# A change to a kernel

A Trainium2 kernel in raw Bass. Each change is traced through the code before it is run; then its result is given, and at the end why.

## The inputs

From the reference program:

~~~python
kernel_name = 'mk_cond_resid_d4_seqx_r8_2f5918'
~~~

The reference program's inputs, by name, type and shape:

~~~text
x: float32 [32, 32, 256]
itok_Bx257_0_4111: int32 [32, 257]
itok_B_37_3939: int32 [32]
itok_B_1_198: int32 [32]
itok_B_0_7: int32 [32]
fside_8xS_0: float32 [8, 32]
L0_cond_Wq: float32 [256, 256]
L0_cond_Wk: float32 [128, 256]
L0_cond_Wv: float32 [128, 256]
L0_cond_Wo: float32 [256, 256]
L0_cond_q_norm_scale: float32 [32]
L0_cond_k_norm_scale: float32 [32]
L0_cond_k_blocks: float32 [4112, 4, 16, 32]
L0_cond_v_blocks: float32 [4112, 4, 16, 32]
L1_cond_weights: float32 [200, 32, 32]
L2_cond_weights: float32 [8, 32, 32]
L3_cond_Wg: float32 [256, 1024]
L3_cond_Wu: float32 [256, 1024]
L3_cond_Wd: float32 [1024, 256]
L3_cond_Ag: float32 [8, 256, 16]
L3_cond_Bg: float32 [8, 16, 1024]
L3_cond_Au: float32 [8, 256, 16]
L3_cond_Bu: float32 [8, 16, 1024]
L3_cond_Ad: float32 [8, 1024, 16]
L3_cond_Bd: float32 [8, 16, 256]
~~~

## The kernel

This version passes the check below. Parts that the changes do not touch are left out, as marked.

~~~python
from contextlib import ExitStack
import concourse.bass as bass
import numpy as np
from concourse import mybir
F32 = mybir.dt.float32
F16 = mybir.dt.float16
F32R = mybir.dt.float32r
I32 = mybir.dt.int32
ALU = mybir.AluOpType
ACT = mybir.ActivationFunctionType
AX = mybir.AxisListType
P = 128
B, T, D = 32, 32, 256
H, G, HD = 8, 4, 32
GS = H // G
HALF = HD // 2
BLOCK, WINDOW = 16, 128
NBLK = 257
CACHE_BLOCKS = 16 * NBLK
GB = P // T
NG = B // GB
NPAIR = NG // 2
KD = D // P
SPAN = WINDOW + T
OLD = 9
SLOTS = 11
WIDTH = SLOTS * BLOCK
BT = 8
NT = B // BT
BK = BT * OLD
BP = BT * SLOTS
BACK = WINDOW // BLOCK
WS = 3
NW = B * WS
KV = 2 * G * HD
KH = G * HD
BELEMS = G * BLOCK * HD
NEW_ROWS = B * T
TILE_ROWS = BK * BLOCK
TILE_AT = np.array([0, TILE_ROWS + B * T])
FF = 1024
NF = FF // P
NR = 128
RANK = 16
SCALE = 256.0 ** -0.5
EPS = 1e-6
THETA = 10000.0
BIG = 2.0 ** 100
TWO_PI = 2.0 * np.pi
PI_PARTS = (6.28125, 0.0019350051879882812, 3.019915981956753e-07)
MAGIC = 1.5 * 2.0 ** 23
PAIR_TOK = 2 * P
def layout(fields):
    at, where = 0, {}
    for name, n in fields:
        where[name] = (at, at + n)
        at += n
    return where, at
# ... lines 59 to 62 left out
C32, C32_N = layout([("tile", NT), ("eighth", BT), ("spread_writer", NW), ("four", NG), ("eye32", B),
                     ("spread_four", P), ("group", GB * NG), ("own", WIDTH)])
def tables():
    p = np.arange(P)
    a = np.zeros((P, C128_N), np.float32)
    def put(arr, where, name, v):
        lo, hi = where[name]
        arr[:, lo:hi] = v
# ... lines 71 to 80 left out
    half = np.arange(HALF, dtype=np.float32) / np.float32(HALF)
# ... lines 82 to 96 left out
    g = np.arange(GB * NG)[None, :]
    put(c, C32, "group", s == (g % NG) * GB + g // NG)
    j, o = np.arange(WIDTH)[None, :] // BLOCK, np.arange(WIDTH)[None, :] % BLOCK
    put(c, C32, "own", (np.minimum(j, OLD - 1) * BT + s % BT) * BLOCK + o + TILE_AT[s // BT % 2])
    return a, b, c
FFN_PIECES = (["lora", "adapt"] + [f"{k}{f}" for f in range(NF) for k in ("gate", "up")]
              + ["down00", "down01", "down10", "down11", "down_lora0", "down_lora1", "tail0", "tail1", "tail2"])
STAGES = ["kt", "exp0", "exp1", "norm0", "norm1", "scores", "den", "pt0", "pt1", "pv", "wo", "mix", "xt", "xf"]
LOOP_ORDER = (
# ... lines 106 to 111 left out
START_PE = [("kt", 0), ("scores", 0), ("first", 0), ("kt", 1), ("prod", 0), ("pt0", 0), ("scores", 1), ("pt1", 0),
            ("pv", 0), ("wo", 0), ("pt0", 1), ("mix", 0), ("pt1", 1), ("xt", 0), ("pv", 1), ("wo", 1), ("mix", 1), ("xt", 1)]
START_ACT = [("kt", 0), ("exp0", 0), ("exp1", 0), ("prod", 0), ("pt0", 0), ("high", "a"), ("exp0", 1), ("pv", 0), ("exp1", 1),
             ("pt0", 1), ("mix", 0), ("high", "g0"), ("xf", 0), ("pv", 1), ("high", "b0"), ("mix", 1), ("xf", 1),
             ("high", "u0"), ("high", "b1")]
START_DVE = [("mask", 0), ("mask", 1), ("kt", 0), ("scores", 0), ("first", 0), ("norm0", 0), ("kt", 1), ("norm1", 0),
             ("scores", 1), ("pt1", 0), ("low", "a"), ("norm0", 1), ("wo", 0), ("norm1", 1), ("pt1", 1),
             ("xf", 0), ("low", "g0"), ("wo", 1), ("low", "b0"), ("xf", 1), ("low", "u0")]
START_POOL = [("gather", 0), ("gather", 1), ("load", 2)]
FIRST_ORDER = (
    [("use", "a"), "lora", "adapt", ("mask", 0), ("low", "b1"), ("use", "g0"), "gate0", ("kt", 0), ("use", "u0"),
     ("use", "b1"), "up0",
     ("scores", 0), ("mask", 1), "gate1", ("first", 1), "up1", ("den", 0), ("prod", 1), "gate2", "up2",
     ("pt0", 0), ("pt1", 0), ("split", "g1"), "gate3", ("pv", 0), ("split", "u1"), "up3", ("wo", 0), ("use", "g1"), "gate4",
     ("mix", 0),
     ("gather", 0), ("load", 3), ("use", "u1"), "up4", ("split", "d0"), "gate5", "up5", ("kt", 1), ("split", "d1"),
# ... lines 128 to 131 left out
def pair_is_first(order):
    return order in (START_PE, START_ACT, START_DVE)
SPLITS = ("a", "g0", "b0", "u0", "b1", "g1", "u1", "d0", "d1", "ad", "bd")
SUMS = 6
KHALF = NG // 2
VK_BANKS = (1, 2, 3, 4)
Q_BANKS = (5, 6, 1, 2)
QT_BANKS = (3, 4, 5, 6)
MIX_BANKS = ((1, 1), (0, 2))
SMALL = {"slots": (0, 0, NT), "writer": (0, 4, 8), "later": (0, 8, 24), "pos": (7, 0, NG), "lens": (7, 32, 64), "subj": (6, 64, 96),
         "scale": (6, 96, 224), "rows": (0, 224, 224 + WIDTH), "place": (0, 400, 400 + B + NG), "bias": (0, 440, 448),
         "qscale": (0, 448, 512)}
def build(nc, x, table, lens, cond, subj, side, Wq, Wk, Wv, Wo, qs, ks, kb, vb, w1, w2,
          Wg, Wu, Wd, Ag, Bg, Au, Bu, Ad, Bd, c128, c96, c32, out):
    ctx = ExitStack()
    with ctx:
        def sb(name, shape, dt=F32):
            return ctx.enter_context(nc.sbuf_tensor(name, shape, dt))
        def share(*layers):
            sizes, made = [], []
            for layer in layers:
                with ExitStack() as inner:
                    made.append([inner.enter_context(nc.sbuf_tensor(name, shape, dt)) for name, shape, dt in layer])
                sizes.append(sum(-(-int(np.prod(shape[1:])) * (2 if dt == F16 else 4) // 32) * 8
                                 for _, shape, dt in layer))
            sb(f"place_of_{layers[0][0][0]}", [P, max(sizes)])
            return made
        def sem(name):
            return ctx.enter_context(nc.semaphore(name))
        table_rows = nc.dram_tensor("table_rows", (2 * TILE_ROWS + NEW_ROWS, KV), F32, kind="Internal").ap()
        mix_rows = nc.dram_tensor("mix_rows", (2, B, T * T), F32, kind="Internal").ap()
        k128 = sb("k128", [P, C128_N])
        k96 = sb("k96", [NW, C96_N])
        k32 = sb("k32", [B, C32_N])
        ones = sb("ones", [P, P])
        primer = sb("primer", [P, 3])
        def c1(name):
            return k128[:, C128[name][0]:C128[name][1]]
        def c9(name):
            return k96[:, C96[name][0]:C96[name][1]]
        def c3(name):
            return k32[:, C32[name][0]:C32[name][1]]
        ident = c1("ident")
# ... lines 175 to 196 left out
        lower, upper = slice(0, FF // 2), slice(FF // 2, FF)
        def thirds(t, c, k=slice(None)):
            return tuple(x[:, k, c] if k != slice(None) else x[:, c] for x in t)
        gu, bb, dd = (gu_raw, gu_high, gu_low), (b_raw, b_high, b_low), (d_raw, d_high, d_low)
        gate_k, up_k, half_d = slice(0, KD), slice(KD, 2 * KD), NF * D // 2
        WEIGHTS = {"a": thirds((a_raw, a_high, a_low), slice(0, 2 * KD * NR)),
# ... lines 203 to 214 left out
        len_i = sb("len_i", [B, 2], I32)
        len_f = sb("len_f", [B, 2])
        bits = sb("bits", [B, 12], I32)
        cond_i = sb("cond_i", [B, 1], I32)
        subj_i = sb("subj_i", [B, 1], I32)
        subj_f = sb("subj_f", [B, 1])
        blk = sb("blk", [B, SLOTS])
        own_blk = sb("own_blk", [B, SLOTS, BT])
        wblk = sb("wblk", [B, B, WS])
        four_len = sb("four_len", [B, NG])
        diag_len = sb("diag_len", [B, B])
# ... lines 226 to 248 left out
        blk_i = sb("blk_i", [BP, NT], I32)
        wblk_f = sb("wblk_f", [NW, 1])
        k_raw = early[:, 0:BELEMS]
        v_raw = early[:, BELEMS:2 * BELEMS]
# ... lines 253 to 262 left out
        moved_by = sb("moved_by", [B, WIDTH])
# ... lines 264 to 270 left out
        R = range(2)
# ... lines 272 to 276 left out
        mask = (sb("mask0", [P, GB, SPAN]), mask1)
# ... lines 278 to 281 left out
        def twin(n):
            return int(n == 1)
        top = [sb(f"top{r}", [P, GB * 2]) for r in R]
        ntop = [sb(f"ntop{r}", [P, GB * 2]) for r in R]
        den = [sb(f"den{r}", [P, GB * 2]) for r in R]
# ... lines 287 to 310 left out
        psum = ctx.enter_context(nc.psum_tensor("bank", [P, 8, 512], F32))
        bank = [psum[:, n, :] for n in range(8)]
        lens_in = sem("lens_in")
        k32_in = sem("k32_in")
# ... lines 315 to 329 left out
        slot_ready = sem("slot_ready")
        slot_psum = sem("slot_psum")
        pos_ready = sem("pos_ready")
        tab_in = sem("tab_in")
        blk_ready = sem("blk_ready")
        k_in = sem("k_in")
        v_in = sem("v_in")
        k_out = [sem(f"k_out{t}") for t in range(NT)]
        v_out = [sem(f"v_out{t}") for t in range(NT)]
        new_out = sem("new_out")
        xt_psum = sem("xt_psum")
        xt_ready = sem("xt_ready")
# ... lines 342 to 378 left out
        kv_in = [sem(f"kv_in{r}") for r in R]
# ... lines 380 to 426 left out
        def xf_half(t, r):
            return t[:, :].rearrange("p (k t) -> p k t", k=KD)[:, :, r * P:(r + 1) * P]
        def over(ap, axis, n):
            ap = ap.unsqueeze(axis)
            shape = list(ap.shape)
            shape[axis] = n
            return ap.broadcast_to(shape)
        LOW_BANKS, HIGH_BANKS = bank[0:4], bank[4:8]
        def turned(r, b):
            return b[1 + 2 * r][:, 0:2 * P]
        def heads(b):
            lo = 0 if b is LOW_BANKS else 4
            return psum[:, lo:lo + 4, 0:2 * T].rearrange("p s (h t) -> p s h t", h=GS)
        def small(name, rows=P):
            at = SMALL[name]
            return psum[0:rows, at[0], at[1]:at[2]]
        blk_rows = psum[0:NW, 7, 0:NT * BP]
        wblk_rows = psum[0:NW, 7, NT * BP:NT * BP + NW]
        later_writes = small("later", NW)
        FFN_BANKS = bank[4:8]
        SCORE = slice(0, 2 * SPAN)
        block = ctx.enter_context(nc.Block())
        @block.sync
        def _(sp):
            sp.dma_start(len_i[:, 0:1], lens.rearrange("(b o) -> b o", o=1)).then_inc(lens_in, 16)
            sp.dma_start(k96[:, :], c96).then_inc(k96_in, 16)
            sp.dma_start(k128[:, 0:C128["hide"][0]], c128[:, 0:C128["hide"][0]]).then_inc(k128_in, 16)
# ... lines 454 to 456 left out
            sp.dma_start(wq_raw[:, :, :], Wq.rearrange("(a p) d -> p a d", p=P)).then_inc(wq_in, 16)
            sp.dma_start(k128[:, C128["hide"][0]:], c128[:, C128["hide"][0]:]).then_inc(masks_in, 16)
            def scatter_rows(t):
                for raw, come, out_sem, at in ((k_raw, k_in, k_out, 0), (v_raw, v_in, v_out, KH)):
                    sp.wait_ge(come, 16 * (t + 1))
                    for g in range(G):
                        lo = int(TILE_AT[t % 2])
                        sp.dma_start(table_rows[lo:lo + TILE_ROWS, at + g * HD:at + (g + 1) * HD].rearrange(
                            "(p o) d -> p o d", o=BLOCK),
                            raw[:, g * BLOCK * HD:(g + 1) * BLOCK * HD].rearrange("p (o d) -> p o d", d=HD)
                        ).then_inc(out_sem[t], 16)
            def new_rows(half):
                sp.wait_ge(v_ready, 2 * half + 2)
                sp.wait_ge(k_ready, half + 1)
                lo = TILE_ROWS + half * NEW_ROWS // 2
                sp.dma_start(table_rows[lo:lo + NEW_ROWS // 2, :].rearrange("(g p) c -> p g c", p=P),
                             new_kv[:, 4 * half:4 * half + 4, :]).then_inc(new_out, 16)
            def mix_blocks():
                sp.wait_ge(mix_out, 32)
                for n, block in enumerate((first_bd, second_bd)):
                    for s in range(GB):
                        sp.dma_start(block[s * T:(s + 1) * T, :, s * T:(s + 1) * T],
                                     mix_rows[n, :, :].rearrange("(g s) (c d) -> s c g d", s=GB, d=T)[s]
                                     ).then_inc(mix_back, 16)
            def gate_up(name, src, a, c):
                sp.dma_start(gu_raw[:, a * KD:(a + 1) * KD, c], src.rearrange("(k p) f -> p k f", p=P)[:, :, c]
                             ).then_inc(w_in[name], 16)
# ... lines 484 to 494 left out
            for a, src in enumerate((Ag, Au)):
                for k in range(KD):
                    at = (a * KD + k) * NR
                    sp.dma_start(a_raw[:, at:at + NR].rearrange("p (n r) -> p n r", r=RANK),
                                 src[:, k * P:(k + 1) * P, :].rearrange("n p r -> p n r")).then_inc(w_in["a"], 16)
            gate_up("g0", Wg, 0, lower)
            sp.wait_ge(zero_set, 2)
            mix_blocks()
            for a, src in enumerate((Bg, Bu)):
                sp.dma_start(b_raw[:, a * FF:(a + 1) * FF], src.rearrange("n r f -> (n r) f")).then_inc(w_in[f"b{a}"], 16)
                if a == 0:
                    gate_up("u0", Wu, 1, lower)
            scatter_rows(1)
            gate_up("g1", Wg, 0, upper)
            gate_up("u1", Wu, 1, upper)
            def next_rows(t):
                for r in R:
                    sp.wait_ge(kv_in[r], 16 * (GB + 1) * 2)
                scatter_rows(t)
            next_rows(2)
            sp.wait_ge(mixer_psum, 2)
            for half in range(2):
                sp.dma_start(d_raw[:, half * half_d:(half + 1) * half_d].rearrange("p (k d) -> p k d", k=NF // 2),
                             Wd[half * FF // 2:(half + 1) * FF // 2, :].rearrange("(k p) f -> p k f", p=P)
                             ).then_inc(w_in[f"d{half}"], 16)
            sp.wait_ge(ssum_ready, SUMS)
            for k in range(NF):
                sp.dma_start(ad_raw[:, k * NR:(k + 1) * NR].rearrange("p (n r) -> p n r", r=RANK),
                             Ad[:, k * P:(k + 1) * P, :].rearrange("n p r -> p n r")).then_inc(w_in["ad"], 16)
            sp.dma_start(bd_raw[:, :], Bd.rearrange("n r f -> (n r) f")).then_inc(w_in["bd"], 16)
            next_rows(3)
            def store(m):
                for r in R:
                    sp.wait_ge(y_ready, 2 * m + r + 1)
                    n = 2 * m + r
                    sp.dma_start(out[GB * n:GB * n + GB, :, :].rearrange("s t d -> (s t) d"),
                                 xs[:, n, :]).then_inc(y_out, 16)
# ... lines 532 to 534 left out
        LOADS = {name: {"a": 2 * KD, "ad": NF}.get(name, 1) for name in SPLITS}
        @block.gpsimd
        def _(pool):
            pool.memset(ones[:, :], 1.0).then_inc(ones_set, 1)
            pool.memset(first_bd[:, :, :], 0.0).then_inc(zero_set, 1)
            pool.memset(second_bd[:, :, :], 0.0).then_inc(zero_set, 1)
            def load_blocks(t):
                for dst, src, seen, done in ((k_raw, kb, k_out, k_in), (v_raw, vb, v_out, v_in)):
                    if t:
                        pool.wait_ge(seen[t - 1], 16 * G)
                    pool.indirect_dma_start(dst, None, src.rearrange("n g o d -> n (g o d)"),
                                            bass.IndirectOffsetOnAxis(ap=blk_i[0:BK, t:t + 1], axis=0)).then_inc(done, 16)
            pool.wait_ge(blk_ready, 1)
            load_blocks(0)
            pool.wait_ge(cond_in, 16)
            pool.wait_ge(subj_in, 16)
            for n, (w, i) in enumerate(((w1, cond_i), (w2, subj_i))):
                pool.indirect_dma_start(mix_raw[:, n, :], None, w.rearrange("n c d -> n (c d)"),
                                        bass.IndirectOffsetOnAxis(ap=i[:, :], axis=0)).then_inc(mix_in, 16)
            pool.indirect_dma_start(side_b[:, :], None, side,
                                    bass.IndirectOffsetOnAxis(ap=subj_i[:, :], axis=0)).then_inc(side_in, 16)
            def prepare(n, r):
                t = n // 2
                pool.wait_ge(place_ready, 1)
                pool.wait_ge(k_out[t], 16 * G)
                pool.wait_ge(v_out[t], 16 * G)
                pool.wait_ge(new_out, 32)
                if t:
                    pool.wait_ge(o_psum, n - 1)
                seen = table_rows if t % 2 else table_rows[0:TILE_ROWS + NEW_ROWS, :]
                for s in range(GB):
                    pool.indirect_dma_start(far[r][:, s, :], None, seen,
                                            bass.IndirectOffsetOnAxis(ap=far_i[:, GB * n + s:GB * n + s + 1], axis=0)
                                            ).then_inc(kv_in[r], 16)
                pool.indirect_dma_start(near[r][:, :], None, seen,
                                        bass.IndirectOffsetOnAxis(ap=near_i[:, n:n + 1], axis=0)
                                        ).then_inc(kv_in[r], 16)
            def normalise(n, r):
                for half in range(2):
                    pool.wait_ge(rden_ready, 2 * n + half + 1)
                    s = slice(2 * half, 2 * half + 2)
                    v = prob[twin(n)][:, s, :, 0:P].rearrange("p s c i -> p (s c) i")
                    scale = rden[r][:, 4 * half:4 * half + 4]
                    pool.tensor_tensor(v, v, over(scale, 2, P), ALU.mult).then_inc(prob_ready, 1)
                    pool.tensor_tensor(prob_near[twin(n)][:, :, s, :].rearrange("p c s i -> p s c i"),
                                       prob[twin(n)][:, s, :, P:SPAN],
                                       over(scale.rearrange("p (s c) -> p s c", c=2), 3, T),
                                       ALU.mult).then_inc(prob_ready, 1)
            for r in R:
                prepare(r, r)
            for r in R:
                pool.wait_ge(kv_in[r], 16 * (GB + 1))
            load_blocks(1)
            def pair_steps(order, m):
                for step in order:
                    if step[0] == "load":
                        load_blocks(step[1])
                    elif step[0] == "gather":
                        if m + 2 < NPAIR:
                            prepare(2 * m + 4 + step[1], step[1])
                    elif step[0] == "den":
                        normalise(2 * m + 2 + step[1], step[1])
# ... lines 597 to 601 left out
        def _(act):
            act.dma_start(tab_i[:, :], table).then_inc(tab_in, 16)
            act.dma_start(k32[:, :], c32).then_inc(k32_in, 16)
            act.dma_start(xs[:, 0:4, :], x[0:16, :, :].rearrange("(g s) t d -> (s t) g d", s=GB)).then_inc(x_in[0], 16)
            for n, s in enumerate((ks, qs)):
                act.dma_start(scale_in_row[:, n, :], s.rearrange("(o d) -> o d", o=1)).then_inc(scale_in, 16)
            act.dma_start(subj_i[:, :], subj.rearrange("(b o) -> b o", o=1)).then_inc(subj_in, 16)
            act.dma_start(cond_i[:, :], cond.rearrange("(b o) -> b o", o=1)).then_inc(cond_in, 16)
            def take_xt(half, k):
                act.wait_ge(xt_psum, 2 * half + k + 1)
                act.copy(x_t[:, k, 4 * half:4 * half + 4, :].rearrange("p g t -> p (g t)"),
                         bank[1 + 2 * half + k][:, :]).then_inc(xt_ready, 1)
            act.wait_ge(ones_set, 1)
            act.activation(primer[:, 0:1], ones[:, 0:1], ACT.Sin)
            act.wait_ge(w_psum, 1)
            act.copy(w_vkq[:, :, 0:KV], bank[5][:, :].rearrange("p (k c) -> p k c", k=KD)).then_inc(w_ready, 1)
            for half in range(2):
                for k in range(KD):
# ... lines 620 to 623 left out
            def take_vk(i):
                act.wait_ge(vk_psum, i + 1)
                src = bank[VK_BANKS[i]][:, :].rearrange("p (t c) -> p t c", t=2)
                n = 2 * i % KHALF
                act.activation(sq[i // 2][:, n * KH:(n + 2) * KH].rearrange("p (t c) -> p t c", c=KH), src[:, :, KH:KV],
                               ACT.Square).then_inc(sq_ready, 1)
                act.copy(new_kv[:, 2 * i:2 * i + 2, KH:KV], src[:, :, 0:KH]).then_inc(v_ready, 1)
            def square_q(i):
                act.wait_ge(q_psum, i + 1)
                act.wait_ge(ssum_ready, i + 1)
                act.activation(sq[i % 2][:, :], bank[Q_BANKS[i]][:, :], ACT.Square).then_inc(sq_ready, 1)
            def root(at, lo, hi):
                act.wait_ge(meansq_ready, at)
                act.activation(rms[:, lo:hi], meansq[:, lo:hi], ACT.Sqrt).then_inc(rms_ready, 1)
            def take_qt(i):
                act.wait_ge(qt_psum, i + 1)
                src = bank[QT_BANKS[i]][:, :].rearrange("p (n s c) -> p (n s) c", n=2, s=GB)
                for c in range(2):
                    last = act.mul(q_bd[:, 2 * i:2 * i + 2, :, c, :, :].rearrange("p n s h t -> p (n s) (h t)"), src,
                                   c1("pair")[:, c:c + 1])
                last.then_inc(qt_ready, 1)
# ... lines 645 to 695 left out
            def take_high(name):
                act.wait_ge(w_in[name], 16 * LOADS[name])
                act.copy(WEIGHTS[name][1], WEIGHTS[name][0]).then_inc(high_ready, 1)
            def h_high_part(m, f):
                act.wait_ge(hf_ready, NF * m + f + 1)
                act.copy(h_high[:, f, :], hf[f % 2][:, :]).then_inc(hhigh_ready, 1)
# ... lines 702 to 738 left out
        def _(dve):
            count = [0]
            def then(ins):
                count[0] += 1
                ins.then_inc(vector_order, 1)
                dve.wait_ge(vector_order, count[0])
            dve.memset(tab_f[:, 0:BACK], 0.0)
            dve.memset(tab_f[:, BACK + NBLK:], 0.0)
            dve.wait_ge(lens_in, 16)
            for k in range(12):
                dve.tensor_scalar(bits[:, k:k + 1], len_i[:, 0:1], k, 1, ALU.logical_shift_right, ALU.bitwise_and)
            then(dve.tensor_scalar(len_i[:, 1:2], len_i[:, 0:1], BLOCK - 1, None, ALU.bitwise_and))
            then(dve.tensor_copy(len_f[:, 0:2], len_i[:, 0:2]))
            dve.wait_ge(k32_in, 16)
            dve.tensor_scalar(four_len[:, :], c3("four"), len_f[:, 0:1], None, ALU.mult)
            dve.tensor_scalar(diag_len[:, :], c3("eye32"), len_f[:, 0:1], None, ALU.mult).then_inc(pos_ready, 1)
            dve.wait_ge(tab_in, 16)
            then(dve.tensor_copy(tab_f[:, BACK:BACK + NBLK], tab_i[:, :]))
            width = SLOTS + 255
            for k in range(7, -1, -1):
                width -= 1 << k
                then(dve.copy_predicated(tab_f[:, 0:width], over(bits[:, 4 + k], 1, width),
                                         tab_f[:, 1 << k:width + (1 << k)]))
            then(dve.tensor_copy(blk[:, :], tab_f[:, 0:SLOTS]))
            dve.tensor_tensor(own_blk[:, :, :], over(blk[:, :], 2, BT), over(c3("eighth"), 1, SLOTS), ALU.mult)
            dve.tensor_tensor(wblk[:, :, :], over(blk[:, BACK:SLOTS], 1, B), over(c3("eye32"), 2, WS), ALU.mult
                              ).then_inc(slot_ready, 1)
            dve.wait_ge(slot_psum, 1)
            dve.tensor_copy(blk_i[:, :], small("slots", BP)).then_inc(blk_ready, 1)
            then(dve.tensor_copy(wblk_f[:, :], small("writer", NW)[:, 0:1]))
            dve.wait_ge(k96_in, 16)
            then(dve.tensor_tensor(wr_off[:, :], c9("wslot"), small("writer", NW)[:, 3:4], ALU.subtract))
            then(dve.tensor_scalar(wr_d[:, :], c9("off"), wr_off[:, 0:1], None, ALU.add))
# ... lines 772 to 775 left out
            dve.scalar_tensor_tensor(later_same[:, :], wblk_rows, wblk_f[:, 0:1], c9("later"), ALU.is_equal, ALU.mult
                                     ).then_inc(later_ready, 1)
            dve.wait_ge(k128_in, 16)
            dve.tensor_scalar(thresh[:, :], small("lens"), -BIG, BIG * WINDOW, ALU.mult, ALU.add)
            then(dve.scalar_tensor_tensor(angle[:, :, :], over(small("pos"), 2, HALF), c1("tok"),
                                          over(c1("freq"), 1, NG), ALU.add, ALU.mult))
# ... lines 782 to 790 left out
            then(dve.scalar_tensor_tensor(r2[:, 1, :], r2[:, 0, :], -1.0, r2[:, 0, :], ALU.mult, ALU.max))
            dve.tensor_scalar(r2[:, 1, :], r2[:, 1, :], -float(np.pi / 2), None, ALU.add).then_inc(arg_ready, 1)
            dve.tensor_tensor(blk_diag[:, :, :], over(blk[:, :], 2, B), over(c3("eye32"), 1, SLOTS), ALU.mult
                              ).then_inc(bdiag_ready, 1)
# ... lines 795 to 802 left out
            then(dve.tensor_copy(subj_f[:, :], subj_i[:, :]))
            dve.tensor_scalar(diag_subj[:, :], c3("eye32"), subj_f[:, 0:1], None, ALU.mult).then_inc(scale_ready, 1)
            dve.wait_ge(brow_psum, 1)
            dve.tensor_scalar(same[:, :, :, :].rearrange("w j t b -> w (j t b)"), blk_rows, wblk_f[:, 0:1], None,
                              ALU.is_equal).then_inc(same_ready, 1)
            def rope_table(n):
                for a, (dst, t) in enumerate(((rope_c, 1), (rope_s, 0))):
                    scale = small("scale")[:, a * 2 * HD:(a + 1) * 2 * HD].rearrange("p (n d) -> p n d", n=2)[:, n, :]
                    last = dve.tensor_tensor(dst[:, n, :, :].rearrange("p g (a f) -> p g a f", a=2),
                                             over(trig[:, t, :, :], 2, 2),
                                             over(scale.rearrange("p (a f) -> p a f", a=2), 1, NG), ALU.mult)
                then(last)
            dve.wait_ge(scale_psum, 1)
            dve.wait_ge(sin_ready, 1)
            dve.tensor_scalar(adapt[:, :], small("subj"), c1("adapter"), None, ALU.is_equal)
            rope_table(0)
            def products(dst_s, dst_c, src, n, groups, nh):
                for a in range(2):
                    mine, other = slice(a * HALF, (a + 1) * HALF), slice((1 - a) * HALF, (2 - a) * HALF)
                    dve.tensor_tensor(dst_s[:, :, :, mine], src[:, :, :, other], over(rope_s[:, n, groups, mine], 2, nh),
                                      ALU.mult)
                return dve.tensor_tensor(dst_c, src, over(rope_c[:, n, groups, :], 2, nh), ALU.mult)
            def by_head(ap, nh):
                return ap.rearrange("p t (h d) -> p t h d", h=nh)
            def k_products(i):
                dve.wait_ge(v_ready, i + 1)
                n = slice(2 * i % KHALF, 2 * i % KHALF + 2)
                products(by_head(k_sin[i // 2][:, n, :], G), by_head(k_cos[i // 2][:, n, :], G),
                         by_head(bank[VK_BANKS[i]][:, :].rearrange("p (t c) -> p t c", t=2)[:, :, KH:KV], G), 0,
                         slice(2 * i, 2 * i + 2), G).then_inc(k_used, 1)
            def sum_squares(j, upto, lo):
                dve.wait_ge(sq_ready, upto)
                dve.tensor_reduce(ssum[:, lo:lo + 16], sq[j % 2][:, :].rearrange("p (a d) -> p a d", d=HD), AX.X, ALU.add
                                  ).then_inc(ssum_ready, 1)
            def mean_squares(upto, lo, hi):
                dve.wait_ge(ssum_ready, upto)
                dve.tensor_scalar(meansq[:, lo:hi], ssum[:, lo:hi], 1.0 / HD, EPS, ALU.mult, ALU.add
                                  ).then_inc(meansq_ready, 1)
            def k_finish(j):
                lo, hi = 16 * j, 16 * (j + 1)
                sum_squares(j, 2 * j + 2, lo)
                mean_squares(j + 1, lo, hi)
                dve.wait_ge(k_used, 2 * j + 2)
                k3 = k_sin[j][:, :, :].rearrange("p t c -> p (t c)")
                then(dve.tensor_tensor(k3, k3, k_cos[j][:, :, :].rearrange("p t c -> p (t c)"), ALU.add))
                dve.wait_ge(rms_ready, j + 1)
                then(dve.reciprocal(rstd[:, lo:hi], rms[:, lo:hi]))
                dve.tensor_tensor(by_head(new_kv[:, 4 * j:4 * j + 4, 0:KH], G), by_head(k_sin[j][:, :, :], G),
                                  over(rstd[:, lo:hi].rearrange("p (t h) -> p t h", h=G), 3, HD), ALU.mult
                                  ).then_inc(k_ready, 1)
            dve.wait_ge(rows_psum, 1)
            won, own = small("rows", B), c3("own")
            then(dve.scalar_tensor_tensor(moved_by[:, :], won, float(TILE_ROWS - 1), own, ALU.add, ALU.subtract))
            then(dve.scalar_tensor_tensor(moved_by[:, :], won, 0.0, moved_by[:, :], ALU.is_gt, ALU.mult))
            then(dve.tensor_tensor(rows[:, :], moved_by[:, :], own, ALU.add))
            width = WIDTH
# ... lines 859 to 871 left out
            dve.wait_ge(place_psum, 1)
            dve.tensor_copy(place_i[:, :], small("place")).then_inc(place_ready, 1)
            dve.wait_ge(mix_in, 32)
            dve.tensor_scalar(mix_raw[:, :, ::T + 1], mix_raw[:, :, ::T + 1], 1.0, None, ALU.add).then_inc(mix_eye, 1)
            def q_sums(i):
                sum_squares(i, 4 + i + 1, NG * G + 16 * i)
            def q_rotate(i):
                dve.wait_ge(q_psum, NPAIR)
                groups = slice(2 * i, 2 * i + 2)
                products(by_head(q_sin[:, groups, :], H), by_head(q_cos[:, groups, :], H),
                         by_head(bank[Q_BANKS[i]][:, :].rearrange("p (t c) -> p t c", t=2), H), 1, groups, H
                         ).then_inc(q_used, 1)
            def q_products(i):
                q_sums(i)
                q_rotate(i)
# ... lines 887 to 904 left out
            dve.wait_ge(masks_in, 16)
            def row(ap, n):
                return ap[:, n, :]
            def make_mask(n):
                if n == 1:
                    dve.wait_ge(qt_psum, NPAIR)
                for s in range(GB):
                    last = dve.scalar_tensor_tensor(mask[twin(n)][:, s, :], c1("posbig"), thresh[:, GB * n + s:GB * n + s + 1],
                                                    c1("hide"), ALU.subtract, ALU.min)
                last.then_inc(mask_ready, 1)
# ... lines 915 to 969 left out
            def h_low_part(m, f):
                dve.wait_ge(hhigh_ready, NF * m + f + 1)
                dve.tensor_tensor(h_low[:, f, :], hf[f % 2][:, :], h_high[:, f, :].bitcast(F32), ALU.subtract
                                  ).then_inc(h_ready, 1)
            def h_whole(m, f):
                b = FFN_BANKS[f % 3]
                at = NF * m + f + 1
                dve.wait_ge(tanh_ready, at)
                dve.scalar_tensor_tensor(gs[f % 2][:, :], th[f % 3][:, :], 1.0, b[:, 0:PAIR_TOK], ALU.add,
                                         ALU.mult).then_inc(gs_ready, 1)
                dve.wait_ge(gs_ready, at)
                dve.scalar_tensor_tensor(hf[f % 2][:, :], b[:, PAIR_TOK:], 0.5, gs[f % 2][:, :], ALU.mult,
                                         ALU.mult).then_inc(hf_ready, 1)
# ... lines 983 to 1033 left out
            def take_low(name):
                dve.wait_ge(high_ready, SPLITS.index(name) + 1)
                raw, high, low = WEIGHTS[name]
                dve.tensor_tensor(low, raw, high.bitcast(F32), ALU.subtract).then_inc(split_ready, 1)
            steps(START_DVE, -1, 0)
            steps(FIRST_ORDER, 0, 1)
# ... lines 1040 to 1044 left out
        def _(pe):
            pe.wait_ge(k32_in, 16)
            pe.wait_ge(ones_set, 1)
            pe.wait_ge(pos_ready, 1)
            pe.matmul(small("writer", NW)[:, 2:4], c3("spread_writer"), len_f[:, 0:2], start=True, stop=True)
            pe.matmul(small("pos"), c3("spread_four"), four_len[:, :], start=True, stop=True)
            pe.matmul(small("lens"), ones[0:B, :], diag_len[:, :], start=True, stop=True)
            pe.wait_ge(slot_ready, 1)
            pe.matmul(small("slots", BP), own_blk[:, :, :].rearrange("s j b -> s (j b)"), c3("tile"), start=True, stop=True)
            pe.matmul(small("writer", NW)[:, 0:2], wblk[:, :, :].rearrange("s w n -> s (w n)"), ones[0:B, 0:2],
                      start=True, stop=True)
            pe.matmul(wblk_rows, ones[0:B, 0:NW], wblk[:, :, :].rearrange("s w n -> s (w n)"), start=True, stop=True
                      ).then_inc(slot_psum, 1)
            pe.wait_ge(later_ready, 1)
            pe.matmul(later_writes, later_same[:, :], writes[:, :], start=True, stop=True).then_inc(later_psum, 1)
            pe.wait_ge(k128_in, 16)
            pe.wait_ge(wvk_in, 32)
# ... lines 1062 to 1073 left out
            pe.matmul(blk_rows, ones[0:B, 0:NW], blk_diag[:, :, :].rearrange("s j m -> s (j m)"), start=True, stop=True
                      ).then_inc(brow_psum, 1)
            def project(i, dst, cols, done):
                for t in range(2):
                    for k in range(KD):
                        last = pe.matmul(bank[dst][:, t * D:(t + 1) * D], x_t[:, k, 2 * i + t, :], w_vkq[:, k, cols],
                                         start=(k == 0), stop=(k == KD - 1))
                last.then_inc(done, 1)
            def project_vk(i):
                pe.wait_ge(xt_ready, 2 + 2 * (i // 2))
                project(i, VK_BANKS[i], slice(0, KV), vk_psum)
            def project_q(i):
                if i >= 2:
                    pe.wait_ge(k_used, i - 1)
                project(i, Q_BANKS[i], slice(KV, 512), q_psum)
            def turn_q(i):
                if i == 0:
                    pe.wait_ge(k_used, 4)
                pe.wait_ge(q_used, i + 1)
                for n in range(2):
                    for h in range(GS):
                        dst = bank[QT_BANKS[i]][:, n * GS * P:(n + 1) * GS * P].rearrange(
                            "p (s h t) -> p h s t", s=GB, h=GS)[:, h, :, :]
                        for k, part in enumerate((q_cos, q_sin)):
                            last = pe.matmul(dst, part[:, 2 * i + n, h * KH:(h + 1) * KH], ident, start=(k == 0),
                                             stop=(k == 1))
                last.then_inc(qt_psum, 1)
# ... lines 1101 to 1103 left out
            pe.matmul(small("scale"), ones[0:1, :], scale_row[:, :, :, :].rearrange("p a n d -> p (a n d)"),
                      start=True, stop=True)
            pe.matmul(small("subj"), ones[0:B, :], diag_subj[:, :], start=True, stop=True).then_inc(scale_psum, 1)
            pe.wait_ge(alive_ready, 1)
            pe.wait_ge(same_ready, 1)
# ... lines 1109 to 1159 left out
            def turn_first(half):
                if half == 0:
                    pe.wait_ge(mix_back, 2 * GB * 16)
                    pe.wait_ge(top_ready, 2)
                else:
                    pe.wait_ge(top_ready, 6)
                for g in range(4):
                    last = pe.transpose(bank[MIX_BANKS[half][0]][:, g * P:(g + 1) * P], first_bd[:, 4 * half + g, :], ident)
                last.then_inc(firstt_psum, 1)
            def compose(half):
                pe.wait_ge(firstt_ready, half + 1)
                for g in range(4):
                    last = pe.matmul(bank[MIX_BANKS[half][1]][:, g * P:(g + 1) * P], first_t[:, 4 * half + g, :],
                                     second_bd[:, 4 * half + g, :], start=True, stop=True)
                last.then_inc(mixer_psum, 1)
# ... lines 1175 to 1268 left out
            def product(dst, w, x, start, stop):
                for n, (a, b) in enumerate(((0, 0), (0, 1), (1, 0))):
                    last = pe.matmul(dst, w[a], x[b], start=start and n == 0, stop=stop and n == 2)
                return last
            def base_product(a, f):
                for k in range(KD):
                    product(FFN_BANKS[f % 3][:, a * PAIR_TOK:(a + 1) * PAIR_TOK],
                            [w[:, a, k, f * P:(f + 1) * P] for w in w_gu], [x[:, k, :] for x in m_xf], k == 0, False)
# ... lines 1277 to 1330 left out
            def down(r, k):
                product(FFN_BANKS[3 - r][:, 0:D], [x[:, k, r * P:(r + 1) * P] for x in m_h],
                        [w[:, k, :] for w in w_d], k == 0, False)
# ... lines 1334 to 1353 left out
NAMES = [("x", "x"), ("itok_Bx257_0_4111", "table"), ("itok_B_37_3939", "lens"), ("itok_B_1_198", "cond"),
# ... lines 1355 to 1359 left out
def kernel(**inputs):
# ... lines 1361 to 1364 left out
    def give(name, a):
        a = np.ascontiguousarray(a)
        arrays[f"in_{name}"] = a
        args[name] = nc.dram_tensor(f"in_{name}", a.shape, mybir.dt.from_np(a.dtype), kind="ExternalInput").ap()
# ... lines 1369 to 1372 left out
    args["out"] = nc.dram_tensor("out", (B, T, D), F32, kind="ExternalOutput").ap()
# ... lines 1374 to 1377 left out
~~~

## The check

Each version is built for the chip and then run in the instruction-level simulator with its race detector on. The run must end, and the outputs must be finite and agree with the reference within bounds. A version can fail by a data race, a semaphore race, a deadlock, NaN or inf, wrong values, a read of memory that it has not written, or a refusal by the build. The simulator fills memory that was never written with NaN and refuses most reads of bytes that still belong to an earlier tile.

## Change 1, to the kernel above

~~~diff
--- before.py
+++ after.py
@@ -28,7 +28,8 @@
 BT = 8
 NT = B // BT
 BK = BT * OLD
-BP = BT * SLOTS
+HB = GB * OLD
+BP = 2 * HB
 BACK = WINDOW // BLOCK
 WS = 3
 NW = B * WS
@@ -36,8 +37,8 @@
 KH = G * HD
 BELEMS = G * BLOCK * HD
 NEW_ROWS = B * T
-TILE_ROWS = BK * BLOCK
-TILE_AT = np.array([0, TILE_ROWS + B * T])
+HALF_ROWS = HB * BLOCK
+HALF_AT = np.array([0, HALF_ROWS + NEW_ROWS])
 FF = 1024
 NF = FF // P
 NR = 128
@@ -97,7 +98,7 @@
     g = np.arange(GB * NG)[None, :]
     put(c, C32, "group", s == (g % NG) * GB + g // NG)
     j, o = np.arange(WIDTH)[None, :] // BLOCK, np.arange(WIDTH)[None, :] % BLOCK
-    put(c, C32, "own", (np.minimum(j, OLD - 1) * BT + s % BT) * BLOCK + o + TILE_AT[s // BT % 2])
+    put(c, C32, "own", (np.minimum(j, OLD - 1) * GB + s % GB) * BLOCK + o + HALF_AT[s // GB % 2])
     return a, b, c
 FFN_PIECES = (["lora", "adapt"] + [f"{k}{f}" for f in range(NF) for k in ("gate", "up")]
               + ["down00", "down01", "down10", "down11", "down_lora0", "down_lora1", "tail0", "tail1", "tail2"])
@@ -121,7 +122,7 @@
 FIRST_ORDER = (
     [("use", "a"), "lora", "adapt", ("mask", 0), ("low", "b1"), ("use", "g0"), "gate0", ("kt", 0), ("use", "u0"),
      ("use", "b1"), "up0",
-     ("scores", 0), ("mask", 1), "gate1", ("first", 1), "up1", ("den", 0), ("prod", 1), "gate2", "up2",
+     ("scores", 0), ("mask", 1), "gate1", ("first", 1), ("den", 0), "up1", ("prod", 1), "gate2", "up2",
      ("pt0", 0), ("pt1", 0), ("split", "g1"), "gate3", ("pv", 0), ("split", "u1"), "up3", ("wo", 0), ("use", "g1"), "gate4",
      ("mix", 0),
      ("gather", 0), ("load", 3), ("use", "u1"), "up4", ("split", "d0"), "gate5", "up5", ("kt", 1), ("split", "d1"),
@@ -138,7 +139,7 @@
 Q_BANKS = (5, 6, 1, 2)
 QT_BANKS = (3, 4, 5, 6)
 MIX_BANKS = ((1, 1), (0, 2))
-SMALL = {"slots": (0, 0, NT), "writer": (0, 4, 8), "later": (0, 8, 24), "pos": (7, 0, NG), "lens": (7, 32, 64), "subj": (6, 64, 96),
+SMALL = {"slots": (0, 0, NT), "writer": (6, 4, 8), "later": (0, 8, 24), "pos": (7, 0, NG), "lens": (7, 32, 64), "subj": (6, 64, 96),
          "scale": (6, 96, 224), "rows": (0, 224, 224 + WIDTH), "place": (0, 400, 400 + B + NG), "bias": (0, 440, 448),
          "qscale": (0, 448, 512)}
 def build(nc, x, table, lens, cond, subj, side, Wq, Wk, Wv, Wo, qs, ks, kb, vb, w1, w2,
@@ -158,7 +159,7 @@
             return made
         def sem(name):
             return ctx.enter_context(nc.semaphore(name))
-        table_rows = nc.dram_tensor("table_rows", (2 * TILE_ROWS + NEW_ROWS, KV), F32, kind="Internal").ap()
+        table_rows = nc.dram_tensor("table_rows", (2 * HALF_ROWS + NEW_ROWS, KV), F32, kind="Internal").ap()
         mix_rows = nc.dram_tensor("mix_rows", (2, B, T * T), F32, kind="Internal").ap()
         k128 = sb("k128", [P, C128_N])
         k96 = sb("k96", [NW, C96_N])
@@ -219,7 +220,7 @@
         subj_i = sb("subj_i", [B, 1], I32)
         subj_f = sb("subj_f", [B, 1])
         blk = sb("blk", [B, SLOTS])
-        own_blk = sb("own_blk", [B, SLOTS, BT])
+        own_blk = sb("own_blk", [B, 2, OLD, GB])
         wblk = sb("wblk", [B, B, WS])
         four_len = sb("four_len", [B, NG])
         diag_len = sb("diag_len", [B, B])
@@ -334,8 +335,7 @@
         blk_ready = sem("blk_ready")
         k_in = sem("k_in")
         v_in = sem("v_in")
-        k_out = [sem(f"k_out{t}") for t in range(NT)]
-        v_out = [sem(f"v_out{t}") for t in range(NT)]
+        rows_out = [[sem(f"rows_out{t}_{half}") for half in range(2)] for t in range(NT)]
         new_out = sem("new_out")
         xt_psum = sem("xt_psum")
         xt_ready = sem("xt_ready")
@@ -440,8 +440,8 @@
         def small(name, rows=P):
             at = SMALL[name]
             return psum[0:rows, at[0], at[1]:at[2]]
-        blk_rows = psum[0:NW, 7, 0:NT * BP]
-        wblk_rows = psum[0:NW, 7, NT * BP:NT * BP + NW]
+        blk_rows = psum[0:NW, 7, 0:SLOTS * B]
+        wblk_rows = psum[0:NW, 7, SLOTS * B:SLOTS * B + NW]
         later_writes = small("later", NW)
         FFN_BANKS = bank[4:8]
         SCORE = slice(0, 2 * SPAN)
@@ -457,18 +457,24 @@
             sp.dma_start(wq_raw[:, :, :], Wq.rearrange("(a p) d -> p a d", p=P)).then_inc(wq_in, 16)
             sp.dma_start(k128[:, C128["hide"][0]:], c128[:, C128["hide"][0]:]).then_inc(masks_in, 16)
             def scatter_rows(t):
-                for raw, come, out_sem, at in ((k_raw, k_in, k_out, 0), (v_raw, v_in, v_out, KH)):
-                    sp.wait_ge(come, 16 * (t + 1))
-                    for g in range(G):
-                        lo = int(TILE_AT[t % 2])
-                        sp.dma_start(table_rows[lo:lo + TILE_ROWS, at + g * HD:at + (g + 1) * HD].rearrange(
-                            "(p o) d -> p o d", o=BLOCK),
-                            raw[:, g * BLOCK * HD:(g + 1) * BLOCK * HD].rearrange("p (o d) -> p o d", d=HD)
-                        ).then_inc(out_sem[t], 16)
+                for half in range(2):
+                    lo = int(HALF_AT[half])
+                    own = slice(half * HB, (half + 1) * HB)
+                    for raw, come, at in ((k_raw, k_in, 0), (v_raw, v_in, KH)):
+                        sp.wait_ge(come, 16 * (t + 1))
+                        for g in range(G):
+                            sp.dma_start(table_rows[lo:lo + HALF_ROWS, at + g * HD:at + (g + 1) * HD].rearrange(
+                                "(p o) d -> p o d", o=BLOCK),
+                                raw[own, g * BLOCK * HD:(g + 1) * BLOCK * HD].rearrange("p (o d) -> p o d", d=HD)
+                            ).then_inc(rows_out[t][half], 16)
+            def next_rows(t):
+                for r in R:
+                    sp.wait_ge(kv_in[r], 16 * (GB + 1) * t)
+                scatter_rows(t)
             def new_rows(half):
                 sp.wait_ge(v_ready, 2 * half + 2)
                 sp.wait_ge(k_ready, half + 1)
-                lo = TILE_ROWS + half * NEW_ROWS // 2
+                lo = HALF_ROWS + half * NEW_ROWS // 2
                 sp.dma_start(table_rows[lo:lo + NEW_ROWS // 2, :].rearrange("(g p) c -> p g c", p=P),
                              new_kv[:, 4 * half:4 * half + 4, :]).then_inc(new_out, 16)
             def mix_blocks():
@@ -504,19 +510,15 @@
                 sp.dma_start(b_raw[:, a * FF:(a + 1) * FF], src.rearrange("n r f -> (n r) f")).then_inc(w_in[f"b{a}"], 16)
                 if a == 0:
                     gate_up("u0", Wu, 1, lower)
-            scatter_rows(1)
+            next_rows(1)
             gate_up("g1", Wg, 0, upper)
             gate_up("u1", Wu, 1, upper)
-            def next_rows(t):
-                for r in R:
-                    sp.wait_ge(kv_in[r], 16 * (GB + 1) * 2)
-                scatter_rows(t)
-            next_rows(2)
             sp.wait_ge(mixer_psum, 2)
             for half in range(2):
                 sp.dma_start(d_raw[:, half * half_d:(half + 1) * half_d].rearrange("p (k d) -> p k d", k=NF // 2),
                              Wd[half * FF // 2:(half + 1) * FF // 2, :].rearrange("(k p) f -> p k f", p=P)
                              ).then_inc(w_in[f"d{half}"], 16)
+            next_rows(2)
             sp.wait_ge(ssum_ready, SUMS)
             for k in range(NF):
                 sp.dma_start(ad_raw[:, k * NR:(k + 1) * NR].rearrange("p (n r) -> p n r", r=RANK),
@@ -539,11 +541,12 @@
             pool.memset(first_bd[:, :, :], 0.0).then_inc(zero_set, 1)
             pool.memset(second_bd[:, :, :], 0.0).then_inc(zero_set, 1)
             def load_blocks(t):
-                for dst, src, seen, done in ((k_raw, kb, k_out, k_in), (v_raw, vb, v_out, v_in)):
-                    if t:
-                        pool.wait_ge(seen[t - 1], 16 * G)
+                if t:
+                    for half in range(2):
+                        pool.wait_ge(rows_out[t - 1][half], 16 * 2 * G)
+                for dst, src, done in ((k_raw, kb, k_in), (v_raw, vb, v_in)):
                     pool.indirect_dma_start(dst, None, src.rearrange("n g o d -> n (g o d)"),
-                                            bass.IndirectOffsetOnAxis(ap=blk_i[0:BK, t:t + 1], axis=0)).then_inc(done, 16)
+                                            bass.IndirectOffsetOnAxis(ap=blk_i[:, t:t + 1], axis=0)).then_inc(done, 16)
             pool.wait_ge(blk_ready, 1)
             load_blocks(0)
             pool.wait_ge(cond_in, 16)
@@ -556,12 +559,12 @@
             def prepare(n, r):
                 t = n // 2
                 pool.wait_ge(place_ready, 1)
-                pool.wait_ge(k_out[t], 16 * G)
-                pool.wait_ge(v_out[t], 16 * G)
+                for half in range(r + 1):
+                    pool.wait_ge(rows_out[t][half], 16 * 2 * G)
                 pool.wait_ge(new_out, 32)
                 if t:
                     pool.wait_ge(o_psum, n - 1)
-                seen = table_rows if t % 2 else table_rows[0:TILE_ROWS + NEW_ROWS, :]
+                seen = table_rows if r else table_rows[0:HALF_ROWS + NEW_ROWS, :]
                 for s in range(GB):
                     pool.indirect_dma_start(far[r][:, s, :], None, seen,
                                             bass.IndirectOffsetOnAxis(ap=far_i[:, GB * n + s:GB * n + s + 1], axis=0)
@@ -745,13 +748,8 @@
             dve.memset(tab_f[:, 0:BACK], 0.0)
             dve.memset(tab_f[:, BACK + NBLK:], 0.0)
             dve.wait_ge(lens_in, 16)
-            for k in range(12):
+            for k in range(11, 3, -1):
                 dve.tensor_scalar(bits[:, k:k + 1], len_i[:, 0:1], k, 1, ALU.logical_shift_right, ALU.bitwise_and)
-            then(dve.tensor_scalar(len_i[:, 1:2], len_i[:, 0:1], BLOCK - 1, None, ALU.bitwise_and))
-            then(dve.tensor_copy(len_f[:, 0:2], len_i[:, 0:2]))
-            dve.wait_ge(k32_in, 16)
-            dve.tensor_scalar(four_len[:, :], c3("four"), len_f[:, 0:1], None, ALU.mult)
-            dve.tensor_scalar(diag_len[:, :], c3("eye32"), len_f[:, 0:1], None, ALU.mult).then_inc(pos_ready, 1)
             dve.wait_ge(tab_in, 16)
             then(dve.tensor_copy(tab_f[:, BACK:BACK + NBLK], tab_i[:, :]))
             width = SLOTS + 255
@@ -760,11 +758,21 @@
                 then(dve.copy_predicated(tab_f[:, 0:width], over(bits[:, 4 + k], 1, width),
                                          tab_f[:, 1 << k:width + (1 << k)]))
             then(dve.tensor_copy(blk[:, :], tab_f[:, 0:SLOTS]))
-            dve.tensor_tensor(own_blk[:, :, :], over(blk[:, :], 2, BT), over(c3("eighth"), 1, SLOTS), ALU.mult)
-            dve.tensor_tensor(wblk[:, :, :], over(blk[:, BACK:SLOTS], 1, B), over(c3("eye32"), 2, WS), ALU.mult
+            dve.wait_ge(k32_in, 16)
+            dve.tensor_tensor(own_blk[:, :, :, :], over(over(blk[:, 0:OLD], 1, 2), 3, GB),
+                              over(c3("eighth").rearrange("s (h b) -> s h b", h=2), 2, OLD), ALU.mult
                               ).then_inc(slot_ready, 1)
+            dve.tensor_tensor(wblk[:, :, :], over(blk[:, BACK:SLOTS], 1, B), over(c3("eye32"), 2, WS), ALU.mult)
+            dve.tensor_scalar(len_i[:, 1:2], len_i[:, 0:1], BLOCK - 1, None, ALU.bitwise_and)
+            for k in range(3):
+                dve.tensor_scalar(bits[:, k:k + 1], len_i[:, 0:1], k, 1, ALU.logical_shift_right, ALU.bitwise_and)
+            then(dve.tensor_scalar(bits[:, 3:4], len_i[:, 0:1], 3, 1, ALU.logical_shift_right, ALU.bitwise_and))
             dve.wait_ge(slot_psum, 1)
             dve.tensor_copy(blk_i[:, :], small("slots", BP)).then_inc(blk_ready, 1)
+            then(dve.tensor_copy(len_f[:, 0:2], len_i[:, 0:2]))
+            dve.tensor_scalar(four_len[:, :], c3("four"), len_f[:, 0:1], None, ALU.mult)
+            dve.tensor_scalar(diag_len[:, :], c3("eye32"), len_f[:, 0:1], None, ALU.mult).then_inc(pos_ready, 1)
+            dve.wait_ge(slot_psum, 2)
             then(dve.tensor_copy(wblk_f[:, :], small("writer", NW)[:, 0:1]))
             dve.wait_ge(k96_in, 16)
             then(dve.tensor_tensor(wr_off[:, :], c9("wslot"), small("writer", NW)[:, 3:4], ALU.subtract))
@@ -852,7 +860,7 @@
                                   ).then_inc(k_ready, 1)
             dve.wait_ge(rows_psum, 1)
             won, own = small("rows", B), c3("own")
-            then(dve.scalar_tensor_tensor(moved_by[:, :], won, float(TILE_ROWS - 1), own, ALU.add, ALU.subtract))
+            then(dve.scalar_tensor_tensor(moved_by[:, :], won, float(HALF_ROWS - 1), own, ALU.add, ALU.subtract))
             then(dve.scalar_tensor_tensor(moved_by[:, :], won, 0.0, moved_by[:, :], ALU.is_gt, ALU.mult))
             then(dve.tensor_tensor(rows[:, :], moved_by[:, :], own, ALU.add))
             width = WIDTH
@@ -1045,14 +1053,15 @@
         def _(pe):
             pe.wait_ge(k32_in, 16)
             pe.wait_ge(ones_set, 1)
+            pe.wait_ge(slot_ready, 1)
+            pe.matmul(small("slots", BP), own_blk[:, :, :, :].rearrange("s h j b -> s (h j b)"), c3("tile"), start=True,
+                      stop=True).then_inc(slot_psum, 1)
             pe.wait_ge(pos_ready, 1)
+            pe.matmul(small("writer", NW)[:, 0:2], wblk[:, :, :].rearrange("s w n -> s (w n)"), ones[0:B, 0:2],
+                      start=True, stop=True)
             pe.matmul(small("writer", NW)[:, 2:4], c3("spread_writer"), len_f[:, 0:2], start=True, stop=True)
             pe.matmul(small("pos"), c3("spread_four"), four_len[:, :], start=True, stop=True)
             pe.matmul(small("lens"), ones[0:B, :], diag_len[:, :], start=True, stop=True)
-            pe.wait_ge(slot_ready, 1)
-            pe.matmul(small("slots", BP), own_blk[:, :, :].rearrange("s j b -> s (j b)"), c3("tile"), start=True, stop=True)
-            pe.matmul(small("writer", NW)[:, 0:2], wblk[:, :, :].rearrange("s w n -> s (w n)"), ones[0:B, 0:2],
-                      start=True, stop=True)
             pe.matmul(wblk_rows, ones[0:B, 0:NW], wblk[:, :, :].rearrange("s w n -> s (w n)"), start=True, stop=True
                       ).then_inc(slot_psum, 1)
             pe.wait_ge(later_ready, 1)
~~~

### Trace

1. Hunks in order.
 - Constants: `HB = GB * OLD` = 36, `BP` goes 88 to 72, `HALF_ROWS` = 576, `HALF_AT` = [0, 1600].
 - Column table "own" is renumbered by half.
 - FIRST_ORDER: ("den", 0) moves ahead of "up1".
 - SMALL "writer" moves from bank 0 to bank 6.
 - `table_rows` shrinks from 3328 to 2176 rows; `own_blk` becomes [32, 2, 9, 4].
 - `k_out`/`v_out` become `rows_out[t][half]`; `blk_rows` is respelled.
 - SP: scatter by half, `next_rows(1)`, and `next_rows(2)` after the d loads.
 - Pool: `load_blocks` and `prepare` waits, `blk_i[:, t:t + 1]`, `seen` chosen by r.
 - DVE: slot path first, length path later.
 - `moved_by` uses HALF_ROWS. PE: the slots matmul goes first, and `slot_psum` reaches 2.

2. Do leftover names or shapes break the build? `TILE_ROWS`, `TILE_AT`, `k_out` and `v_out` have no use left in the printed lines. `blk_rows` was 4*88 = 352 columns and is now 11*32 = 352; with `wblk_rows` it ends at 448, inside 512. The blocks matmul feeds 11*32 = 352 columns, so it fits. The slots output is [72, 4] against lhsT [32, 72] and "tile" [32, 4]. `blk_i` is [72, 4], and its column feeds the 72 rows that BK gave before. Shapes agree.

3. Does `own_blk` hold the right blocks? `over(over(blk[:, 0:OLD], 1, 2), 3, GB)` is [32, 2, 9, 4]. The eighth mask becomes [32, 2, 4], then [32, 2, 9, 4]. Three free dims are already used by `rope_table`'s output. Row q = 36h + 4j + b in column t receives blk[8t + 4h + b, j].
 - First, q = 0, t = 0: sequence 0, slot 0.
 - Middle, q = 41, t = 1: h = 1, j = 1, b = 1, sequence 13, slot 1.
 - Last, q = 71, t = 3: sequence 31, slot 8.

4. Does "own" name the same rows? Sequence 13, slot 1 gives (1*4 + 13%4)*16 + HALF_AT[13//4 % 2] = 80 + 1600 = 1680. The scatter puts partition 41 (local 5 in half 1) at 1600 + 5*16 = 1680, so they match. Sequence 31, slot 8, offset 15 gives (32+3)*16 + 15 + 1600 = 2175, the last of 2176 rows. New rows are written at 576 to 1599, and `moved_by` adds HALF_ROWS - 1 to a winner counted from 1, giving 576 upward. The addressing is consistent.

5. Does a gather see all its rows, and no row in flight? Group n = 2t + r covers sequences 8t + 4r to 8t + 4r + 3, exactly half r. For r = 0, `seen` is rows 0:1600, half 0 plus new rows, and the waits are `rows_out[t][0]` and `new_out`. The half-1 scatter writes from 1600 up, disjoint. For r = 1 the whole table is seen, and `for half in range(r + 1)` waits for both halves. Each half receives K 4 + V 4 = 8 DMAs, 128, and 16 * 2 * G = 128. Full counts are awaited, as the Trainium skill page on DMA requires.

6. Can the next scatter overwrite rows still being gathered? `next_rows(t)` waits for `kv_in[r]` at 80t. A prepare adds 4 + 1 DMAs, 80. So t = 1, 2, 3 wait for 80, 160, 240 on both r, the gathers of tile t - 1 complete. The next increments come from tile t gathers, which need `rows_out[t]`, issued after the wait. No foreign increment can fill the count.

7. Is `k_raw` reused too early? `load_blocks(t)` waits for both halves of tile t - 1 at 128, covering all 16 reads of both raw buffers. `k_in` reaches 16(t + 1) only through load t, and load t + 1 cannot start before scatter t. Ordered.

8. Does the new SP order deadlock?
 - `next_rows(1)` needs prepares 0 and 1, then load 1; Pool does exactly those before START_POOL. They need `new_out` 32 and the tile 0 scatter, whose SP calls lie in left-out lines.
 - `sp.wait_ge(mixer_psum, 2)` needs ("prod", 1) on PE. Weights g0, u0, b0, b1 precede it on SP, and g1, u1 are queued behind tile 1 only.
 - `next_rows(2)` needs gathers 2 and 3 and load 2, all in START_POOL, with `o_psum` 1 and 2 from the start steps. Pool's ("gather", 0) stands behind ("den", 0) and waits for scatter 2; neither prints a need for prod 1 to follow that gather.
 - `next_rows(3)` needs `kv_in[1]` at 240, so gather 5, which needs `o_psum` 4. Only stores remain behind it on SP, and load 3 itself waits only for scatter 2. No cycle in the printed lines.

9. Do the d loads lose a guard? They formerly followed the `kv_in` 160 waits; now only `mixer_psum` 2 stands before them. The layer sharing of `d_raw` is left out, so this stays undecided, though the explicit mixer wait is kept.

10. DVE reorder: is anything read early? `bits` 11 down to 4 are written before the `then` on the tab copy, ahead of `copy_predicated`. `len_i[:, 1:2]` precedes `then(... bits[:, 3:4] ...)`, and `len_f` is copied after it. `four_len` follows the `then` on `len_f`. `wblk` has no increment of its own, yet its first reader is after `pos_ready`, carried by the later `diag_len`; `own_blk` reads `blk` after a `then`. The skill calls VectorE strict FIFO, and a completed `then` also lies between. The stale-read warning is met.

11. PE and PSUM: PE issues slots into bank 0, `slot_psum` 1, then waits for `pos_ready`, which DVE raises after the `blk_i` read. No unordered access shares bank 0 here. The writer matmuls go to bank 6 and the rest to bank 7; `slot_psum` becomes 2 on the last. DVE reads the writer columns only after 2. PE then waits for `later_ready`, past the printed writer reads. Each writer matmul is a closed group on its own columns, and a bit clear leaves data intact. Lines 1062 to 1073 may use bank 6, but they stand after `later_ready`. Increment 2 cannot precede DVE's wait for 1. This closes.

12. Does the den/up1 swap matter? Pool, ScalarE, VectorE and TensorE walk the same list. On Pool only `normalise(2, 0)` uses it, and its order against other Pool steps is unchanged. The bodies of the other engines' steps are left out.

13. Weighing: no fault is met. The riskiest access is the group-0 gather beside the half-1 scatter, closed by `table_rows[0:HALF_ROWS + NEW_ROWS, :]` and the `rows_out[t][half]` wait. The remaining doubt is the sharing of `d_raw` and the unseen steps. The forecast is a pass.

Verdict before the run: it passes the check (chance of passing: 80 in 100).

### Result

The version passed the check. It also gave the right result on a Trainium2 chip.

## Why change 1 passed

A near version failed with a semaphore race:

~~~text
SemaphoreRace: Pool (I-235) waits for semaphore $135 k_out0 >= 64, which can be met by SP (I-61) (incremented it to 16), SP (I-62) (incremented it to 32), SP (I-63) (incremented it to 48), SP (I-64) (incremented it to 64) and also by SP (I-71) (incremented it to 80), SP (I-72) (incremented it to 96), SP (I-73) (incremented it to 112), SP (I-74) (incremented it to 128): on hardware the wait may pass after either.
~~~

From that version to this one:

~~~diff
--- before.py
+++ after.py
@@ -336,6 +336,5 @@
         k_in = sem("k_in")
         v_in = sem("v_in")
-        k_out = [sem(f"k_out{t}") for t in range(NT)]
-        v_out = [sem(f"v_out{t}") for t in range(NT)]
+        rows_out = [[sem(f"rows_out{t}_{half}") for half in range(2)] for t in range(NT)]
         new_out = sem("new_out")
         xt_psum = sem("xt_psum")
@@ -462,5 +461,5 @@
                     lo = int(HALF_AT[half])
                     own = slice(half * HB, (half + 1) * HB)
-                    for raw, come, out_sem, at in ((k_raw, k_in, k_out, 0), (v_raw, v_in, v_out, KH)):
+                    for raw, come, at in ((k_raw, k_in, 0), (v_raw, v_in, KH)):
                         sp.wait_ge(come, 16 * (t + 1))
                         for g in range(G):
@@ -468,5 +467,5 @@
                                 "(p o) d -> p o d", o=BLOCK),
                                 raw[own, g * BLOCK * HD:(g + 1) * BLOCK * HD].rearrange("p (o d) -> p o d", d=HD)
-                            ).then_inc(out_sem[t], 16)
+                            ).then_inc(rows_out[t][half], 16)
             def next_rows(t):
                 for r in R:
@@ -543,7 +542,8 @@
             pool.memset(second_bd[:, :, :], 0.0).then_inc(zero_set, 1)
             def load_blocks(t):
-                for dst, src, seen, done in ((k_raw, kb, k_out, k_in), (v_raw, vb, v_out, v_in)):
-                    if t:
-                        pool.wait_ge(seen[t - 1], 16 * G * 2)
+                if t:
+                    for half in range(2):
+                        pool.wait_ge(rows_out[t - 1][half], 16 * 2 * G)
+                for dst, src, done in ((k_raw, kb, k_in), (v_raw, vb, v_in)):
                     pool.indirect_dma_start(dst, None, src.rearrange("n g o d -> n (g o d)"),
                                             bass.IndirectOffsetOnAxis(ap=blk_i[:, t:t + 1], axis=0)).then_inc(done, 16)
@@ -560,6 +560,6 @@
                 t = n // 2
                 pool.wait_ge(place_ready, 1)
-                pool.wait_ge(k_out[t], 16 * G * (r + 1))
-                pool.wait_ge(v_out[t], 16 * G * (r + 1))
+                for half in range(r + 1):
+                    pool.wait_ge(rows_out[t][half], 16 * 2 * G)
                 pool.wait_ge(new_out, 32)
                 if t:
~~~

The riskiest place is the r = 0 gather, which starts after half of a tile's scatter. SP issues the half-1 DMAs without waiting for half 0 to land.

The near version counted both halves of K on `k_out[t]` and waited in `prepare` with `pool.wait_ge(k_out[t], 16 * G * (r + 1))`, which is 64 for r = 0. The message shows that I-61 to I-64 (16 to 64) and I-71 to I-74 (80 to 128) can both meet that wait. By the loop order in `scatter_rows`, the first four are half 0's K DMAs and the last four half 1's.

The Trainium skill's DMA page gives the rule: engines finish independently, so increments from later DMAs on a shared semaphore can fill the count before an earlier DMA has landed. The gather could then read half-0 rows that have not landed.

The passing version uses `.then_inc(rows_out[t][half], 16)`. Each semaphore receives 4 K and 4 V DMAs, 8 * 16 = 128, and `pool.wait_ge(rows_out[t][half], 16 * 2 * G)` waits for exactly 128, its full total. No half-1 increment can fill half 0's count.

For r = 0, `seen` is `table_rows[0:HALF_ROWS + NEW_ROWS, :]`, rows 0 to 1599, while half 1 writes from 1600. Reuse by the next tile is held by `sp.wait_ge(kv_in[r], 16 * (GB + 1) * t)`.

The trace in hindsight. The forecast was right. Step 5 decided it: one semaphore per half, 8 DMAs, 128 awaited out of 128, and disjoint rows for r = 0. Steps 6 and 7 closed the reuse of `table_rows` and of the raw buffers at 80t and at 128 per half. Recounting gave 352 and 448 columns, row 1680 for sequence 13, and row 2175 as the last of 2176. One phrase of step 9 is false: `mixer_psum` 2 is not the only wait before the d loads, since `next_rows(1)` waits for `kv_in[r]` at 80 on both r earlier on SP. Step 9 left the sharing of `d_raw` open on left-out lines, and steps 8, 11 and 12 rested partly on unseen code. The pass shows no deadlock and no detected race in this run; the correct chip run agrees but does not prove every timing.

To carry over. When a scatter is split so that a reader may start after its first part, check that each part has its own semaphore and that the reader waits for that semaphore's full total, not for a partial count of one shared with later DMAs in flight, unless the later increments are ordered after the wait or after the increments that it counts.
